# A change to a kernel

A Trainium2 kernel in raw Bass for eight cores. Each change is traced through the code before it is run; then its result is given, and at the end why.

## The inputs

From the reference program:

~~~python
kernel_name = 'mk_early_fusion_d1_tok_img256_r4_07d63d'
~~~

The reference program's inputs, by name, type and shape, before any split over the cores:

~~~text
x: float32 [8, 1, 1024, 64]
txt: float32 [8, 512, 64]
L0_tok_d_gamma_batched: float32 [1024, 1024]
L0_tok_Wq: float32 [64, 64]
L0_tok_bq: float32 [64]
L0_tok_Wk: float32 [64, 64]
L0_tok_bk: float32 [64]
L0_tok_Wv: float32 [64, 64]
L0_tok_bv: float32 [64]
L0_tok_Wo: float32 [64, 64]
L0_tok_bo: float32 [64]
L0_tok_prelu_a: float32 []
L0_attn_fw_norm: float32 [64]
L0_attn_fw_in_proj: float32 [256, 64]
L0_attn_fw_conv_w: float32 [128, 4]
L0_attn_fw_conv_b: float32 [128]
L0_attn_fw_x_proj: float32 [36, 128]
L0_attn_fw_dt_w: float32 [128, 4]
L0_attn_fw_dt_b: float32 [128]
L0_attn_fw_A_log: float32 [128, 16]
L0_attn_fw_D: float32 [128]
L0_attn_fw_out_proj: float32 [64, 128]
L0_attn_bw_norm: float32 [64]
L0_attn_bw_in_proj: float32 [256, 64]
L0_attn_bw_conv_w: float32 [128, 4]
L0_attn_bw_conv_b: float32 [128]
L0_attn_bw_x_proj: float32 [36, 128]
L0_attn_bw_dt_w: float32 [128, 4]
L0_attn_bw_dt_b: float32 [128]
L0_attn_bw_A_log: float32 [128, 16]
L0_attn_bw_D: float32 [128]
L0_attn_bw_out_proj: float32 [64, 128]
L0_ffn_attention_mask: float32 [8, 1, 1, 1024]
L0_ffn_wr: float32 [64, 1]
L0_ffn_br: float32 [1]
L0_ffn_w1: float32 [64, 256]
L0_ffn_b1: float32 [256]
L0_ffn_w2: float32 [256, 64]
L0_ffn_b2: float32 [64]
~~~

## The kernel

This version passes the check below. Parts that the changes do not touch are left out, as marked.

~~~python
from contextlib import ExitStack
import concourse.bass as bass
import concourse.mybir as mybir
from concourse.alu_op_type import AluOpType as ALU
F32 = mybir.dt.float32
BF16 = mybir.dt.bfloat16
ACT = mybir.ActivationFunctionType
AX_X = mybir.AxisListType.X
NCORES = 8
P = 128
DM = 64
TI, TX = 1024, 512
L = TI + TX
NT, NI = L // P, TI // P
DI = 128
NS = 16
RK = 4
CH = 512
NC = L // CH
TC = CH // P
HID = 4 * DM
KK = L // 2 - 1
EPS = 1e-5
TAPS = 4
UNITS = [(1, 2), (0, 0), (0, 1), (1, 1), (0, 2), (1, 0)]
NU = len(UNITS)
# ... lines 27 to 40 stand in the diff
def at_least(eng, sem, value):
    if value > 0:
        eng.wait_ge(sem, value)
def build(nc, T, out):
    with ExitStack() as ctx:
        def sb(name, shape, dt=F32):
            return ctx.enter_context(nc.sbuf_tensor(name, shape, dt))
        def sem(name):
            return ctx.enter_context(nc.semaphore(name))
        psum = ctx.enter_context(nc.psum_tensor("psum", [P, 8, 512], F32))
        bank = [psum[:, i, :] for i in range(8)]
        W = {}
        packs = {}
        for pname, pack in (("mix", PACK_MIX), ("ssm", PACK_SSM), ("ffn", PACK_FFN)):
            packs[pname] = sb(f"{pname}_weights", [P, width(pack)])
            o = 0
            for name, n in pack:
                W[name] = packs[pname][:, o:o + n]
                o += n
        ident = W["ident"]
# ... lines 61 to 68 stand in the diff
        q_ext = sb("q_ext", [P, TI])
        k_ext = sb("k_ext", [P, TI])
        v_all = sb("v_all", [P, NI, DM])
        mixed = sb("mixed", [P, 4, CH])
        r_t = sb("r_t", [P, 2, CH])
        y_bias = sb("y_bias", [P, TC, DM])
# ... lines 75 to 77 left out
        x_rms = sb("x_rms", [P, NC, TC, 2, DM])
        stat = sb("stat", [P, NC, 10, TC])
        S1, MEAN, VE, LOG, R0, NW, RSTD, VAR, RSTD2, R2 = range(10)
        x_pair = sb("x_pair", [P, L + 8])
        xc = sb("xc", [P, 2, L])
        sz = sb("sz", [P, 2, L])
# ... lines 84 to 107 stand in the diff
        stat3 = sb("stat3", [P, 10, NT])
        WT, Q = VAR, RSTD2
        row_sum = sb("row_sum", [P, 2, NT])
        threshold = sb("threshold", [P, NT])
        later = sb("later", [P, 1])
        ones_b = sb("ones_b", [P, P], BF16)
# ... lines 114 to 123 left out
        pick_done = sem("pick_filled")
        qk_mm, qk_copied = sem("qk_multiplied"), sem("qk_copied")
        v_mm = sem("v_multiplied")
        sc_mm, sc_mixed, ret_mm = sem("scores_multiplied"), sem("scores_mixed"), sem("retained_added")
# ... lines 128 to 131 left out
        xn_turned, xn_copied = sem("normed_turned"), sem("normed_copied")
        conv_mm, silu_done = sem("conv_multiplied"), sem("silu_done")
        raw_mm, rep_mm = sem("raw_delta_multiplied"), sem("bc_multiplied")
# ... lines 135 to 147 stand in the diff
        x_summed = sem("x_summed")
        turned3, xt_copied = sem("turned3"), sem("xl_turned_copied")
        row_mm, row_copied = sem("weight_row_multiplied"), sem("weight_row_copied")
# ... lines 151 to 157 left out
        def tiles(c):
            return slice(TC * c, TC * (c + 1))
        def cols(c):
            return slice(CH * c, CH * (c + 1))
# ... lines 162 to 183 stand in the diff
            other = c - 1 if d == 0 else c + 1
            return max(chunk_ready(x) for x in (c, other) if 0 <= x < NC)
        TURN_BANK = {0: 4, 1: 5, 2: 5}
# ... lines 187 to 193 stand in the diff
            sp.dma_start(packs["mix"][:, :], T["pack_mix"]).then_inc(mix_in, 16)
            for i in range(8):
                hh, s = i // 4, 2 * (i % 4)
# ... lines 197 to 213 stand in the diff
                    .then_inc(out_stored, 16)
            sp.wait_ge(out_stored, 32)
        @block.gpsimd
# ... lines 217 to 258 stand in the diff
            pool.wait_ge(x_summed, NC)
            pool.wait_ge(final, 5)
            g_.tensor_tensor(y_out[:, 0:TC, :], y_out[:, 0:TC, :], x_sum[:, 0:TC, :], ALU.add).then_inc(out_ready, 1)
        @block.scalar
        def _(act):
            a = nc.scalar
            act.dma_start(resid[:, NI:NT, :], T["txt"].rearrange("(t p) d -> p t d", p=P)).then_inc(txt_in, 16)
            act.dma_start(packs["ssm"][:, :], T["pack_ssm"]).then_inc(ssm_in, 16)
            act.dma_start(packs["ffn"][:, :], T["pack_ffn"]).then_inc(ffn_in, 16)
            nc.scalar.preload_act_table_set("natural_log_exp_and_others")
            for i in range(2):
                act.wait_ge(qk_mm, i + 1)
                a.activation(q_ext[:, cols(i)], bank[i][:, :], ACT.Copy)
                a.activation(k_ext[0:DM, cols(i)], bank[i][DM:P, :], ACT.Copy).then_inc(qk_copied, 1)
            act.wait_ge(v_mm, 1)
            a.activation(v_all[:, :, :], bank[2][:, :].rearrange("p (s d) -> p s d", s=NI), ACT.Copy).then_inc(qk_copied, 1)
            def retained(hh):
                act.wait_ge(ret_mm, NI * (hh + 1))
                a.activation(r_t[:, hh, :], bank[4 + hh][:, :], ACT.Copy).then_inc(ret_copied, 1)
            def roots(c):
                n = chunk_ready(c) - 1
                for k, (step, src) in enumerate(((6, VE), (13, R2))):
# ... lines 281 to 283 left out
                    a.activation(stat[:, c, R0, :], stat[:, c, LOG, :], ACT.Exp, scale=-0.5).then_inc(ln_exp, 1)
            def normed(c):
# ... lines 286 to 288 left out
                a.activation(x_pair[DM:P, 2 + CH * c:2 + CH * (c + 1)], bank[TURN_BANK[c]][DM:P, :], ACT.Copy).then_inc(xn_copied, 1)
            def silus(u):
                d, c = UNITS[u]
                act.wait_ge(conv_mm, 2 * u + 1)
                a.activation(xc[:, d, cols(c)], bank[CONV_BANK[u]][:, :], ACT.Silu, bias=W["conv_b"][:, d:d + 1]).then_inc(silu_done, 1)
                act.wait_ge(conv_mm, 2 * u + 2)
                a.activation(sz[:, d, cols(c)], bank[CONV_BANK[u] + 1][:, :], ACT.Silu).then_inc(silu_done, 1)
            def raw(u):
                d, _ = UNITS[u]
                act.wait_ge(raw_mm, u + 1)
# ... lines 299 to 337 stand in the diff
            retained(0)
            roots(0)
            retained(1)
# ... lines 341 to 345 left out
            for u in range(2, NU):
                silus(u)
            act.wait_ge(prep_v, 5)
# ... lines 349 to 356 stand in the diff
                a.activation(stat3[:, LOG, tiles(c)], stat3[:, VE, tiles(c)], ACT.Ln).then_inc(n3_log, 1)
                act.wait_ge(n3_log, m + 1)
                a.activation(stat3[:, R0, tiles(c)], stat3[:, LOG, tiles(c)], ACT.Exp, scale=-0.5).then_inc(n3_exp, 1)
            def turned(m):
                c = FINAL_ORDER[m]
                act.wait_ge(turned3, m + 1)
                for odd in range(2):
                    a.activation(xl_t[0:DM, cols(c)].rearrange("p (t o q) -> p t o q", o=2, q=P)[:, :, odd, :],
                                 SIDE[DM * odd:DM * (odd + 1), 0:2 * P].rearrange("p (t q) -> p t q", q=P),
                                 ACT.Copy).then_inc(xt_copied, 1)
            def weight_row(m):
# ... lines 368 to 387 stand in the diff
                    a.activation(hid[:, hg, cols(FINAL_ORDER[m])], bank[HID_BANKS[m] + hg][:, :], ACT.Gelu_apprx_tanh,
                                 bias=W["b_1"][:, hg:hg + 1]).then_inc(hid_done, 1)
            def ffn_out(m):
                c = FINAL_ORDER[m]
                act.wait_ge(ffn_mm, m + 1)
                for odd in range(2):
                    rows = slice(DM * odd, DM * (odd + 1))
# ... lines 395 to 414 left out
        def _(pe):
            t_ = nc.tensor
            def mm(o, lhsT, rhs, start=True, stop=True, **kw):
                return t_.matmul(o, lhsT, rhs, start=start, stop=stop, **kw)
# ... lines 419 to 421 left out
            for i in range(2):
                mm(bank[i][:, :], W["w_qk"], x_t[:, cols(i)]).then_inc(qk_mm, 1)
# ... lines 424 to 428 left out
            def score(j):
                hh, s = divmod(j, NI)
                at_least(pe, sc_mixed, j - 3)
                mm(bank[j % 4][:, :], k_ext[:, s * P:(s + 1) * P], q_ext[:, cols(hh)]).then_inc(sc_mm, 1)
            def retain(j):
                hh, s = divmod(j, NI)
                rows = slice(DM * (s % 2), DM * (s % 2) + DM)
                pe.wait_ge(sc_mixed, j + 1)
# ... lines 437 to 451 left out
            def conv(u):
# ... lines 453 to 456 left out
                at_least(pe, silu_done, 2 * max((w + 1 for w in range(u) if CONV_BANK[w] == CONV_BANK[u]), default=0))
                if 0 < CONV_BANK[u] + 1 < 4:
                    pe.wait_ge(sc_mixed, 2 * NI)
                mm(bank[CONV_BANK[u]][:, :], tap_w[:, d, 0, :], x_pair[:, o:o + CH], stop=False)
                mm(bank[CONV_BANK[u]][:, :], tap_w[:, d, 1, :], x_pair[:, o + 2:o + 2 + CH], start=False).then_inc(conv_mm, 1)
                mm(bank[CONV_BANK[u] + 1][:, :], gate_w[:, d, :], x_pair[:, at:at + CH]).then_inc(conv_mm, 1)
# ... lines 463 to 500 stand in the diff
                    if j % 2 == 0:
                        pe.wait_ge(gamma_in[j // 2], 16)
                    score(j)
# ... lines 504 to 518 left out
                if j == NI + 3:
                    mixer_out(0)
            mixer_out(1)
            turn(0)
            conv(1)
# ... lines 524 to 541 stand in the diff
                last.then_inc(turned3, 1)
            def router(m):
                pe.wait_ge(ffn_in, 16)
                pe.wait_ge(xt_copied, 2 * m + 2)
                mm(SIDE[:, :], W["w_r"], xl_t[:, cols(FINAL_ORDER[m])]).then_inc(row_mm, 1)
            def weight_columns(m):
                pe.wait_ge(row_copied, m + 1)
                for q in range(TC):
# ... lines 550 to 579 stand in the diff
                for hg in range(2):
                    mm(bank[HID_BANKS[m] + hg][:, :], W["w_1"][:, hg * P:(hg + 1) * P], xl_t[:, cols(FINAL_ORDER[m])])\
                        .then_inc(hid_mm, 1)
            def ffn_out(m):
                c = FINAL_ORDER[m]
                for hg in range(2):
                    pe.wait_ge(hid_done, 2 * m + hg + 1)
                    last = mm(bank[HID_BANKS[m]][:, :], W["w_2"][:, hg * P:(hg + 1) * P], hid[:, hg, cols(c)],
                              start=hg == 0, stop=hg == 1)
# ... lines 589 to 594 stand in the diff
            def ranks(k):
                j = COMPARE_ORDER[k]
                pe.wait_ge(compared, k + 1)
                for t in range(j, NT):
                    last = mm(bank[3][:, t:t + 1], higher[:, j, t * P:(t + 1) * P], ones_b[:, 0:1],
                              start=False, stop=k == NT - 1, skip_group_check=True)
# ... lines 601 to 622 left out
        def _(dve):
# ... lines 624 to 627 left out
            def mix(j):
# ... lines 629 to 632 left out
                v.tensor_tensor(mixed[:, j % 4, :], gamma[:, hh, s, :], bank[j % 4][:, :], ALU.mult).then_inc(sc_mixed, 1)
            def prelus(hh):
# ... lines 635 to 639 left out
                v.tensor_tensor(y_bias[:, :, :], y, bias, ALU.add).then_inc(prelu, 1)
                dve.wait_ge(prelu, n + 1)
                v.tensor_scalar(y_neg[:, :, :], y_bias[:, :, :], 0.0, W["slope"][:, 0:1], ALU.min, ALU.mult).then_inc(prelu, 1)
# ... lines 643 to 652 left out
            def norm(c):
# ... lines 654 to 676 left out
                for i, step in enumerate(steps):
# ... lines 678 to 680 left out
                    if i == 0 and c >= TI // CH:
                        dve.wait_ge(txt_in, 16)
                    if i == 6:
                        dve.wait_ge(ln_exp, 2 * n + 1)
                    if i == 14:
# ... lines 686 to 739 stand in the diff
                mix(j)
            dve.wait_ge(ssm_in, 16)
            for d in range(2):
                v.scalar_tensor_tensor(
                    tap_w[:, d, :, :],
                    W["in_x"][:, d * DI:(d + 1) * DI].rearrange("p (o c) -> p o c", o=1).to_broadcast([P, 2, DI]),
# ... lines 746 to 748 left out
                v.tensor_scalar(gate_w[:, d, :], W["in_z"][:, d * DI:(d + 1) * DI], W["norm"][:, d:d + 1], None,
                                ALU.mult).then_inc(prep_v, 1)
            dve.wait_ge(a_exp, 1)
            v.tensor_scalar(a_neg[:, :], a_neg[:, :], -1.0, None, ALU.mult).then_inc(prep_v, 1)
# ... lines 753 to 766 left out
            v.tensor_reduce(later[:, :], W["before"], AX_X, ALU.add).then_inc(thr, 1)
            dve.wait_ge(thr, 1)
            for j in range(NT):
                v.tensor_scalar(threshold[:, j:j + 1], later[:, :], -1.0, float(KK - (NT - 1 - j) * P),
                                ALU.mult, ALU.add).then_inc(thr, 1)
            v.memset(xl_t[DM:P, :], 1.0)
# ... lines 773 to 781 stand in the diff
                def st(k):
                    return stat3[:, k, tiles(c)]
                todo = [
                    lambda: v.tensor_reduce(st(S1), x, AX_X, ALU.add),
                    lambda: v.tensor_scalar(st(MEAN), st(S1), 1.0 / DM, None, ALU.mult),
                    lambda: v.tensor_tensor(y, x, over(st(MEAN), DM), ALU.subtract),
                    lambda: v.tensor_tensor(sq, y, y, ALU.mult),
                    lambda: v.tensor_reduce(st(VAR), sq, AX_X, ALU.add),
                    lambda: v.tensor_scalar(st(VE), st(VAR), 1.0 / DM, EPS, ALU.mult, ALU.add),
                    *newton(st, RSTD, VE),
                    lambda: v.tensor_tensor(y, y, over(st(RSTD), DM), ALU.mult),
                ]
                assert len(todo) == N3_OPS
                for i in steps:
                    at_least(dve, n3, N3_OPS * m + i)
                    if i == 0:
                        dve.wait_ge(added, max(k + 1 for k in range(NU) if UNITS[k][1] == c))
                    if i == 6:
                        dve.wait_ge(n3_exp, m + 1)
                    todo[i]().then_inc(n3, 1)
            def weight_column(m):
                dve.wait_ge(wcol_mm, m + 1)
                v.tensor_copy(stat3[:, WT, tiles(FINAL_ORDER[m])], SIDE[:, 0:TC]).then_inc(wcol_done, 1)
            def compare(j):
# ... lines 806 to 810 left out
                last = v.scalar_tensor_tensor(hi[:, lo:up], w_row[:, lo:up], w, W["before"], ALU.is_le, ALU.mult,
                                              accum_out=row_sum[:, 0, j:j + 1])
                if j < NT - 1:
                    last = v.tensor_scalar(hi[:, up:L], w_row[:, up:L], w, 0.0, ALU.is_le, ALU.add,
                                           accum_out=row_sum[:, 1, j:j + 1])
                last.then_inc(compared, 1)
            def last_gate():
                d, c = UNITS[NU - 1]
# ... lines 819 to 842 stand in the diff
            skip(NU - 1)
            last_gate()
# ... lines 845 to 858 left out
            dve.wait_ge(compared, NT)
            dve.wait_ge(thr, 1 + NT)
            q = st3(Q)
            v.tensor_tensor(q, row_sum[:, 0, :], threshold[:, :], ALU.add).then_inc(final, 1)
            dve.wait_ge(final, 1)
            v.tensor_tensor(q, q, row_sum[:, 1, :], ALU.add).then_inc(final, 1)
            dve.wait_ge(final, 2)
            dve.wait_ge(ranked, NT)
            v.tensor_tensor(q, bank[3][:, 0:NT], q, ALU.is_lt).then_inc(final, 1)
            dve.wait_ge(final, 3)
            v.tensor_tensor(q, q, st3(WT), ALU.mult).then_inc(final, 1)
            dve.wait_ge(final, 4)
            dve.wait_ge(y_turned, NC)
            for k, (lo, up) in enumerate(((0, 8), (8, NT))):
                v.tensor_tensor(y_out[:, lo:up, :], bank[4 + k][:, 0:(up - lo) * DM].rearrange("p (t d) -> p t d", d=DM),
                                over(q[:, lo:up], DM), ALU.mult).then_inc(final, 1)
            dve.wait_ge(final, 6)
            dve.wait_ge(x_summed, NC)
            v.tensor_tensor(y_out[:, TC:NT, :], y_out[:, TC:NT, :], x_sum[:, TC:NT, :], ALU.add).then_inc(final, 1)
def pack(layout, arrays):
    import numpy as np
    parts = []
# ... lines 881 to 883 left out
    return np.ascontiguousarray(np.concatenate(parts, axis=1))
def layouts(I):
# ... lines 886 to 890 left out
    def both(n):
        return [np.asarray(I[f"L0_attn_{d}_{n}"]) for d in ("fw", "bw")]
    def side(arrays):
        return np.concatenate(arrays, axis=1)
    def down(*arrays):
        return np.concatenate(arrays, axis=0)
# ... lines 897 to 903 stand in the diff
    A["w_o2"] = down(tok("Wo"), tok("Wo"))
    A["b_o"] = np.repeat(tok("bo")[None], P, axis=0)
    A["slope"] = np.repeat(tok("prelu_a").reshape(1, 1), P, axis=0)
    A["ident"] = eye
    A["in_x"] = side([down(w[0:DI].T, w[0:DI].T) for w in both("in_proj")])
    none = np.zeros((DM, DI), np.float32)
    A["in_z"] = side([down(none, w[DI:].T) if d == 0 else down(w[DI:].T, none) for d, w in enumerate(both("in_proj"))])
    taps = [w.T if d == 0 else w.T[::-1] for d, w in enumerate(both("conv_w"))]
# ... lines 912 to 925 stand in the diff
    A["b_2"] = col(np.concatenate([ffn("b2"), ffn("b2")]))
    A["w_r"] = np.repeat(down(ffn("wr"), ffn("br")[None]), P, axis=1)
    A["before"] = np.triu(np.ones((P, P), np.float32), 1)
    return {"pack_mix": pack(PACK_MIX, A), "pack_ssm": pack(PACK_SSM, A), "pack_ffn": pack(PACK_FFN, A)}
def kernel(**inputs):
# ... lines 931 to 938 left out
    T = {n: nc.dram_tensor(f"in_{n}", a.shape, F32, kind="ExternalInput").ap() for n, a in maps[0].items()}
# ... lines 940 to 944 left out
~~~

## The check

Each version is built for the chip and then run in the instruction-level simulator with its race detector on. The run must end, and the outputs must be finite and agree with the reference within bounds. A version can fail by a data race, a semaphore race, a deadlock, NaN or inf, wrong values, a read of memory that it has not written, or a refusal by the build. The simulator fills memory that was never written with NaN and refuses most reads of bytes that still belong to an earlier tile. The race detector takes semaphore waits and drains, with what follows from them, as order. Queue order serves between TensorE's matmuls and transposes, except in the row-tile case below; on another engine it does not order a compute instruction's write after an earlier compute instruction's read, whatever the distance. It also counts as data races, when nothing orders them, two engines on one PSUM bank and 32-partition quadrant, reads included; two matmuls from different row tiles of one tiling mode into one bank and quadrant; and two Pool instructions in which different Q7 cores both read or both write the same 16 partitions, the cores being counted from each operand's start partition. A wait on an engine's compute instruction covers its earlier compute instructions. Most reads of SBUF or PSUM bytes last written under another tensor's name are refused, padding included.

## Change 1, to the kernel above

~~~diff
--- before.py
+++ after.py
@@ -27,14 +27,11 @@
 NORM_ORDER = [2, 0, 1]
 FINAL_ORDER = [1, 2, 0]
 HID_BANKS, EARLY_RANKS = [0, 2, 0], 2
-GS = 4
-GC = 2
-NG = NS // GS
-SEG = CH + 1
+TPC, NSTRIP, PAIRS = 16, 4, 8
 PACK_MIX = [("w_qk", 2 * DM), ("w_v", DM), ("w_o2", DM), ("b_o", DM), ("slope", 1), ("ident", P)]
-PACK_SSM = [("in_x", 2 * DI), ("conv_w", 2 * 2 * DI), ("norm", 2), ("in_z", 2 * DI), ("bc_rep", 2 * 96),
-            ("xp_dt", 2 * DI), ("dt_w", 2 * DI), ("out_w", 2 * DM), ("a_log", 2 * NS), ("conv_b", 2),
-            ("dt_b", 2), ("skip_d", 2), ("fold", 32), ("part_mask", 2)]
+PACK_SSM = [("in_x", 2 * DI), ("conv_w", 2 * 2 * DI), ("norm", 2), ("in_z", 2 * DI), ("bc", 2 * 2 * NS),
+            ("xp_dt", 2 * DI), ("dt_w", 2 * DI), ("out_w", 2 * DM), ("a_log", 2 * TPC), ("conv_b", 2),
+            ("dt_b", 2), ("skip_d", 2), ("fold", 32), ("gather", 4 * 32)]
 PACK_FFN = [("w_1", HID), ("b_1", 2), ("w_2", 2 * P), ("b_2", 1), ("w_r", P), ("before", P)]
 def width(pack):
     return sum(n for _, n in pack)
@@ -61,8 +58,9 @@
         tap_w = sb("tap_w", [P, 2, 2, DI])
         gate_w = sb("gate_w", [P, 2, DI])
         delta_w = sb("delta_w", [DI, 2, DI])
-        a_neg = sb("a_neg", [DI, 2 * NS])
-        pick = sb("pick", [96, 2 * NS, P], BF16)
+        a_neg = sb("a_neg", [P, 2 * TPC])
+        pick = sb("pick", [P, 32, NS])
+        bc_w = sb("bc_w", [P, 2, 2, P])
         resid = sb("resid", [P, NT, DM])
         x_t = sb("x_t", [P, TI])
         gamma = sb("gamma", [P, 2, NI, CH])
@@ -84,24 +82,22 @@
         delta = sb("delta", [P, 2, CH])
         soft = sb("soft", [P, CH])
         du = sb("du", [P, 2, CH])
-        parts = sb("parts", [96, 2, CH], BF16)
-        high = sb("high", [96, 2, CH], BF16)
-        rest = sb("rest", [96, CH])
-        states = sb("states", [P, 3, 2, GS * SEG + 1])
-        decay, drive, h = (states[:, i, :, :] for i in range(3))
-        carry = sb("carry", [P, 2, NS])
-        c_all, y_part = (gamma[:, i, :, :].rearrange("p (s k) t -> p s k t", s=2) for i in range(2))
+        b_all = sb("b_all", [P, 2, CH])
+        c_all = sb("c_all", [P, 2, CH])
+        states = sb("states", [P, (TPC + 6) * CH])
+        h_back, drive = states[:, 0:TPC * CH], states[:, TPC * CH:(TPC + 6) * CH]
+        h = [gamma[:, :, :, :].rearrange("p h s t -> p (h s) t"),
+             h_back.rearrange("p (k t) -> p k t", k=TPC)]
+        drive = drive.rearrange("p (s i t) -> p s i t", s=3, i=2)
+        y_part = sb("y_part", [P, 4, 2, CH])
         y_gate = sb("y_gate", [P, CH])
-        c_row = sb("c_row", [2 * NS, 2, CH])
-        c_dram = nc.dram_tensor("c_rows", (NU, NS, CH), F32, kind="Internal").ap()
         def carve(flat, *sizes):
             at = [sum(sizes[:i]) for i in range(len(sizes))]
             return [flat[:, o:o + n] for o, n in zip(at, sizes)]
         hid, y_t = carve(gamma[:, :, :, :].rearrange("p h s t -> p (h s t)"), 2 * L, L // 2)
         w_row, xl_t = x_pair[:, 0:L], mixed[:, :, :].rearrange("p r t -> p (r t)")[:, 0:L]
         hid = hid.rearrange("p (g t) -> p g t", g=2)
-        higher, = carve(states[:, :, :, :].rearrange("p b s t -> p (b s t)"), NT * L // 2)
-        higher = higher.bitcast(BF16).rearrange("p (j t) -> p j t", j=NT)
+        higher = states[:, 0:NT * L // 2].bitcast(BF16).rearrange("p (j t) -> p j t", j=NT)
         xl, sq3 = (b[:, :, :, :].rearrange("p c t d -> p (c t) d") for b in (x_mid, x_sq))
         x_sum, y_out = (b.rearrange("p (t d) -> p t d", t=NT) for b in
                         carve(x_rms[:, :, :, :, :].rearrange("p c t a d -> p (c t a d)"), *[NT * DM] * 2))
@@ -135,13 +131,10 @@
         abs_done, relu_done = sem("abs_done"), sem("relu_done")
         sexp_done, slog_done = sem("soft_exp_done"), sem("soft_log_done")
         delta_done, du_done = sem("delta_done"), sem("du_done")
-        part1, rest_done, part2, parts_done = sem("part1"), sem("rest_done"), sem("part2"), sem("parts_done")
-        c_row_done, c_stored = sem("c_row_copied"), sem("c_row_stored")
-        c_in = [sem(f"c_in{i}") for i in range(2)]
-        b_mm, c_mm, c_copied = sem("b_spread"), sem("c_spread"), sem("c_copied")
+        b_copied, c_copied, c_mm = sem("b_copied"), sem("c_copied"), sem("c_multiplied")
+        dl_mm, du_mm = sem("delta_spread"), sem("du_spread")
         decay_done, drive_done = sem("decay_done"), sem("drive_done")
-        carry_in, scanned, carry_out = sem("carry_in"), sem("scanned"), sem("carry_out")
-        part_done, state_added = sem("c_product"), sem("state_added")
+        scanned, part_done, state_added = sem("scanned"), sem("c_product"), sem("state_added")
         skip_done, gated, out_mm, added = sem("skip_added"), sem("gated"), sem("out_multiplied"), sem("out_added")
         n3 = sem("norm3_step")
         n3_log, n3_exp = sem("norm3_log"), sem("norm3_exp")
@@ -162,22 +155,12 @@
         def over(ap, n):
             t = ap.shape[1]
             return ap.rearrange("p (t o) -> p t o", o=1).to_broadcast([P, t, n])
-        def seg_data(buf, slot):
-            return buf[:, slot, 1:1 + GS * SEG].rearrange("p (k t) -> p k t", k=GS)[:, :, 0:CH]
-        def seg_set(buf, slot, d):
-            o = 0 if d == 0 else SEG
-            if d == 0:
-                return buf[:, slot, 0:GS * SEG].rearrange("p (k t) -> p k t", k=GS)[:, :, 0:1]
-            return buf[:, slot, 1:1 + GS * SEG].rearrange("p (k t) -> p k t", k=GS)[:, :, CH:CH + 1]
-        def seg_end(buf, slot, d):
-            o = CH - 1 if d == 0 else 0
-            return buf[:, slot, 1:1 + GS * SEG].rearrange("p (k t) -> p k t", k=GS)[:, :, o:o + 1]
-        def seg_all(buf, slot, d):
-            if d == 0:
-                return buf[:, slot, 0:GS * SEG]
-            return buf[:, slot, GS * SEG:0:-1]
-        def group(u, g):
-            return NG * u + g
+        def pair(u, j):
+            return PAIRS * u + j
+        def unit_before(u):
+            d, c = UNITS[u]
+            before = c - 1 if d == 0 else c + 1
+            return UNITS.index((d, before)) if 0 <= before < NC else None
         def chunk_ready(c):
             return NORM_ORDER.index(c) + 1
         def needs(d, c):
@@ -187,7 +170,8 @@
         CONV_BANK = [6, 0, 2, 4, 6, 0]
         COMPARE_ORDER = [*range(TC, NT), *range(TC)]
         PRELU_OPS, LN_OPS, N3_OPS = 3, 20, 11
-        B_BANK, C_BANK, Y_BANK, SIDE = 0, bank[4], 5, bank[7]
+        DL_BANK, DU_BANK, Y_BANK, SIDE = 0, 4, bank[6], bank[7]
+        LAST_OUT = bank[5]
         @block.sync
         def _(sp):
             sp.dma_start(x_t[0:DM, :], T["x_t"]).then_inc(x_in, 16)
@@ -197,17 +181,6 @@
                 sp.dma_start(gamma[:, hh, s:s + 2, :],
                              T["gamma_t"][s * P:(s + 2) * P, cols(hh)].rearrange("(s p) t -> p s t", p=P))\
                     .then_inc(gamma_in[i], 16)
-            for u in range(NU):
-                sp.wait_ge(c_row_done, u + 1)
-                sp.dma_start(c_dram[u], c_row[NS:2 * NS, u % 2, :]).then_inc(c_stored, 16)
-                sp.wait_ge(c_stored, 16 * (u + 1))
-                for g in range(NG):
-                    G = group(u, g)
-                    at_least(sp, part_done, 2 * (G - 1))
-                    if G == 0:
-                        sp.wait_ge(sc_mixed, 2 * NI)
-                    rows = c_dram[u, GS * g + GC:GS * (g + 1), :].rearrange("(o k) t -> o k t", o=1)
-                    sp.dma_start(c_all[:, G % 2, GC:GS, :], rows.to_broadcast([P, GS - GC, CH])).then_inc(c_in[G % 2], 16)
             for lo, up, ready, value in ((TC, NT, final, 7), (0, TC, out_ready, 1)):
                 sp.wait_ge(ready, value)
                 sp.dma_start(out[lo * P:up * P, :].rearrange("(t p) d -> p t d", p=P), y_out[:, lo:up, :])\
@@ -217,42 +190,41 @@
         def _(pool):
             g_ = nc.gpsimd
             g_.memset(x_pair[:, :], 0.0)
-            g_.memset(decay[:, :, ::SEG], 0.0)
-            g_.memset(carry[:, :, :], 0.0)
             g_.memset(zero_b[:, :], 0.0)
             g_.memset(ones_b[:, :], 1.0).then_inc(pool_fills, 1)
-            def split(u):
-                pool.wait_ge(rest_done, u + 1)
-                g_.tensor_tensor(high[:, u % 2, :], rest[:, :], W["part_mask"][0:96, 1:2].to_broadcast([96, CH]),
-                                 ALU.mult).then_inc(part2, 1)
-                pool.wait_ge(part2, u + 1)
-                at_least(pool, c_mm, NG * GC * (u - 1))
-                at_least(pool, b_mm, NS * (u - 1))
-                g_.tensor_tensor(parts[:, u % 2, :], rest[:, :], high[:, u % 2, :], ALU.subtract).then_inc(parts_done, 1)
-            def c_product(u, g):
-                G = group(u, g)
-                pool.wait_ge(scanned, G + 1)
-                for i in range(2):
-                    two = slice(2 * i, 2 * i + 2)
-                    if i == 0:
-                        pool.wait_ge(c_copied, GC * (G + 1))
-                    else:
-                        pool.wait_ge(c_in[G % 2], 16 * (G // 2 + 1))
-                    at_least(pool, state_added, GS * (G - 2) + 2 * i + 2)
-                    g_.tensor_tensor(y_part[:, G % 2, two, :], seg_data(h, G % 2)[:, two, :], c_all[:, G % 2, two, :],
-                                     ALU.mult).then_inc(part_done, 1)
+            def finish_delta(u):
+                pool.wait_ge(slog_done, u + 1)
+                pool.wait_ge(relu_done, u + 1)
+                g_.tensor_tensor(delta[:, u % 2, :], delta[:, u % 2, :], soft[:, :], ALU.add).then_inc(delta_done, 1)
+            def delta_x(u):
+                d, c = UNITS[u]
+                pool.wait_ge(delta_done, u + 1)
+                pool.wait_ge(silu_done, 2 * u + 1)
+                at_least(pool, du_mm, 2 * pair(u - 1, 0))
+                g_.tensor_tensor(du[:, u % 2, :], delta[:, u % 2, :], xc[:, d, cols(c)], ALU.mult).then_inc(du_done, 1)
+            def c_product(u, j):
+                J, (d, _) = pair(u, j), UNITS[u]
+                pool.wait_ge(scanned, 2 * J + 2)
+                pool.wait_ge(c_copied, u + 1)
+                at_least(pool, state_added, 2 * (J - 3))
+                g_.tensor_tensor(y_part[:, J % 4, :, :], h[d][:, 2 * j:2 * j + 2, :],
+                                 c_all[:, u % 2, :].rearrange("p (o t) -> p o t", o=1).to_broadcast([P, 2, CH]),
+                                 ALU.mult).then_inc(part_done, 1)
             def gate(u):
                 d, c = UNITS[u]
                 pool.wait_ge(skip_done, u + 1)
                 g_.tensor_tensor(y_gate[:, :], y_gate[:, :], sz[:, d, cols(c)], ALU.mult).then_inc(gated, 1)
-            split(0)
+            finish_delta(0)
+            delta_x(0)
             for u in range(NU):
-                for g in range(NG):
-                    c_product(u, g)
-                    if g == 1 and u + 1 < NU:
-                        split(u + 1)
-                    if g == 2 and u > 0:
+                for j in range(PAIRS):
+                    c_product(u, j)
+                    if j == 2 and u + 1 < NU:
+                        finish_delta(u + 1)
+                    if j == 3 and u > 0:
                         gate(u - 1)
+                    if j == 4 and u + 1 < NU:
+                        delta_x(u + 1)
             for m, c in enumerate(FINAL_ORDER):
                 pool.wait_ge(n3, N3_OPS * (m + 1))
                 g_.tensor_tensor(x_sum[:, tiles(c), :], resid[:, tiles(c), :], xl[:, tiles(c), :], ALU.add).then_inc(x_summed, 1)
@@ -299,39 +271,40 @@
                 at_least(act, delta_done, u)
                 a.activation(soft[:, :], SIDE[:, :], ACT.Abs, bias=W["dt_b"][:, d:d + 1]).then_inc(abs_done, 1)
                 at_least(act, du_done, u - 1)
+                at_least(act, dl_mm, 2 * pair(u - 1, 0))
                 a.activation(delta[:, u % 2, :], SIDE[:, :], ACT.Relu, bias=W["dt_b"][:, d:d + 1]).then_inc(relu_done, 1)
             def softplus(u):
                 act.wait_ge(abs_done, u + 1)
                 a.activation(soft[:, :], soft[:, :], ACT.Exp, scale=-1.0).then_inc(sexp_done, 1)
                 act.wait_ge(sexp_done, u + 1)
                 a.activation(soft[:, :], soft[:, :], ACT.Ln, bias=1.0).then_inc(slog_done, 1)
-            def first_part(u):
+            def b_copy(u):
                 act.wait_ge(rep_mm, u + 1)
-                at_least(act, parts_done, u - 1)
-                at_least(act, c_stored, 16 * (u - 1))
-                a.activation(c_row[:, u % 2, :], SIDE[0:2 * NS, :], ACT.Copy).then_inc(c_row_done, 1)
-                a.activation(high[:, u % 2, :], SIDE[0:96, :], ACT.Copy, scale=W["part_mask"][0:96, 0:1]).then_inc(part1, 1)
-            def decays(u, g):
-                G, (d, _) = group(u, g), UNITS[u]
-                if g == 0:
-                    act.wait_ge(delta_done, u + 1)
-                at_least(act, scanned, G - 1)
-                for k in range(GS):
-                    n = GS * g + k
-                    a.activation(seg_data(decay, G % 2)[:, k, :], delta[:, u % 2, :], ACT.Exp,
-                                 scale=a_neg[:, d * NS + n:d * NS + n + 1]).then_inc(decay_done, 1)
-            def c_copies(u, g):
-                G = group(u, g)
-                at_least(act, part_done, 2 * (G - 2) + 1)
-                for k in range(GC):
-                    act.wait_ge(c_mm, GC * G + k + 1)
-                    a.activation(c_all[:, G % 2, k, :], C_BANK[:, :], ACT.Copy).then_inc(c_copied, 1)
+                at_least(act, drive_done, pair(u - 1, 0))
+                a.activation(b_all[:, u % 2, :], SIDE[:, :], ACT.Copy).then_inc(b_copied, 1)
+            def c_copy(u):
+                act.wait_ge(c_mm, u + 1)
+                at_least(act, part_done, pair(u - 1, 0))
+                a.activation(c_all[:, u % 2, :], SIDE[:, :], ACT.Copy).then_inc(c_copied, 1)
+            def decays(J):
+                u, j = divmod(J, PAIRS)
+                d, _ = UNITS[u]
+                for i in range(2):
+                    act.wait_ge(dl_mm, 2 * J + i + 1)
+                    o, n = bank[DL_BANK + 2 * (J % 2) + i], d * TPC + 2 * j + i
+                    a.activation(o[:, :], o[:, :], ACT.Exp, scale=a_neg[:, n:n + 1]).then_inc(decay_done, 1)
             act.wait_ge(pool_fills, 1)
             roots(2)
             normed(2)
             act.wait_ge(ssm_in, 16)
-            a.activation(pick[:, :, :], W["fold"][0:96, :].rearrange("p (m o) -> p m o", o=1).to_broadcast([96, 2 * NS, P]),
+            a.activation(pick[:, :, :], W["fold"].rearrange("p (m o) -> p m o", o=1).to_broadcast([P, 32, NS]),
                          ACT.Copy).then_inc(pick_done, 1)
+            for d in range(2):
+                for k in range(2):
+                    o = (2 * d + k) * NS
+                    a.activation(bc_w[:, d, k, :].rearrange("p (o n) -> p o n", o=8),
+                                 W["bc"][:, o:o + NS].rearrange("p (o n) -> p o n", o=1).to_broadcast([P, 8, NS]),
+                                 ACT.Copy).then_inc(pick_done, 1)
             a.activation(a_neg[:, :], W["a_log"], ACT.Exp).then_inc(a_exp, 1)
             act.wait_ge(prep_mm, 1)
             a.activation(delta_w[:, :, :], bank[7][:, 0:2 * DI].rearrange("p (d c) -> p d c", d=2), ACT.Copy).then_inc(prep_a, 1)
@@ -349,8 +322,10 @@
             nc.scalar.preload_act_table_set("natural_log_exp_and_others")
             raw(0)
             softplus(0)
-            first_part(0)
-            decays(0, 0)
+            b_copy(0)
+            c_copy(0)
+            decays(0)
+            decays(1)
             def root3(m):
                 c = FINAL_ORDER[m]
                 act.wait_ge(n3, N3_OPS * m + 6)
@@ -368,20 +343,20 @@
                 act.wait_ge(row_mm, m + 1)
                 a.activation(w_row[:, cols(FINAL_ORDER[m])], SIDE[:, :], ACT.Copy).then_inc(row_copied, 1)
             for u in range(NU):
-                for g in range(NG):
-                    if u == NU - 1 and g == 3:
+                for j in range(PAIRS):
+                    if u == NU - 1 and j == 6:
                         root3(0)
-                    if g + 1 < NG:
-                        decays(u, g + 1)
-                    elif u + 1 < NU:
-                        decays(u + 1, 0)
-                    c_copies(u, g)
+                    if pair(u, j) + 2 < NU * PAIRS:
+                        decays(pair(u, j) + 2)
                     if u + 1 < NU:
-                        if g == 0:
+                        if j == 0:
                             raw(u + 1)
+                        if j == 1:
                             softplus(u + 1)
-                        if g == 1:
-                            first_part(u + 1)
+                        if j == 2:
+                            b_copy(u + 1)
+                        if j == 3:
+                            c_copy(u + 1)
             def hidden(m):
                 for hg in range(2):
                     act.wait_ge(hid_mm, 2 * m + hg + 1)
@@ -463,38 +438,53 @@
             def raw_delta(u):
                 d, c = UNITS[u]
                 pe.wait_ge(silu_done, 2 * u + 1)
-                at_least(pe, rest_done, u)
+                at_least(pe, c_copied, u)
+                at_least(pe, added, u - 2)
                 mm(SIDE[:, :], delta_w[:, d, :], xc[:, d, cols(c)]).then_inc(raw_mm, 1)
-            def rep(u):
+            def b_rows(u):
                 d, c = UNITS[u]
                 pe.wait_ge(relu_done, u + 1)
-                mm(SIDE[0:96, :], W["bc_rep"][:, d * 96:(d + 1) * 96], xc[:, d, cols(c)]).then_inc(rep_mm, 1)
+                mm(SIDE[:, :], bc_w[:, d, 0, :], xc[:, d, cols(c)]).then_inc(rep_mm, 1)
+            def c_rows(u):
+                d, c = UNITS[u]
+                pe.wait_ge(b_copied, u + 1)
+                mm(SIDE[:, :], bc_w[:, d, 1, :], xc[:, d, cols(c)]).then_inc(c_mm, 1)
             def project(u):
                 d, _ = UNITS[u]
                 pe.wait_ge(gated, u + 1)
-                o = bank[Y_BANK + u % 2]
+                if u < NU - 1:
+                    pe.wait_ge(c_copied, min(u + 3, NU))
+                    o = SIDE
+                else:
+                    pe.wait_ge(drive_done, NU * PAIRS)
+                    o = LAST_OUT
                 for i in range(TC):
                     last = mm(o[:, i * DM:(i + 1) * DM], y_gate[:, i * P:(i + 1) * P], W["out_w"][:, d * DM:(d + 1) * DM])
                 last.then_inc(out_mm, 1)
-            def spread_b(i):
-                u, n = divmod(i, NS)
-                if n == 0:
-                    pe.wait_ge(parts_done, u + 1)
-                at_least(pe, drive_done, i // 2 - 1)
-                mm(bank[B_BANK + i % 4][:, :], pick[:, n, :], parts[:, u % 2, :]).then_inc(b_mm, 1)
-            def spread_c(G, k):
-                u, n = divmod(GS * G + k, NS)
-                at_least(pe, c_copied, GC * G + k)
-                mm(C_BANK[:, :], pick[:, NS + n, :], parts[:, u % 2, :]).then_inc(c_mm, 1)
-            def add_state(i):
-                u, n = divmod(i, NS)
-                G = i // GS
-                if n == 0:
-                    at_least(pe, added, u - 1)
-                if i % 2 == 0:
-                    pe.wait_ge(part_done, i // 2 + 1)
-                mm(bank[Y_BANK + u % 2][:, :], ident, y_part[:, G % 2, i % GS, :], start=n == 0, stop=n == NS - 1)\
-                    .then_inc(state_added, 1)
+            def strip(J, i):
+                return (2 * J + i) % NSTRIP
+            def spread(o, J, i, data):
+                k = 2 * (J % PAIRS) + i
+                rows = slice(32 * strip(J, i), 32 * strip(J, i) + 32)
+                kk = k // NSTRIP
+                return mm(o[:, :], pick[rows, 8 * kk:8 * kk + 8, :].rearrange("p m n -> p (m n)"), data[rows, :])
+            def spread_delta(J, i):
+                u = J // PAIRS
+                pe.wait_ge(delta_done, u + 1)
+                at_least(pe, scanned, 2 * (J - 2) + i + 1)
+                spread(bank[DL_BANK + 2 * (J % 2) + i], J, i, delta[:, u % 2, :]).then_inc(dl_mm, 1)
+            def spread_du(J, i):
+                u = J // PAIRS
+                pe.wait_ge(du_done, u + 1)
+                at_least(pe, drive_done, J)
+                spread(bank[DU_BANK + i], J, i, du[:, u % 2, :]).then_inc(du_mm, 1)
+            def add_state(J, i):
+                u, j = divmod(J, PAIRS)
+                kk, s = (2 * j + i) // NSTRIP, strip(J, i)
+                at_least(pe, skip_done, u)
+                pe.wait_ge(part_done, J + 1)
+                mm(Y_BANK[32 * s:32 * s + 32, :], W["gather"][:, 32 * kk:32 * kk + 32], y_part[:, J % 4, i, :],
+                   start=kk == 0, stop=kk == 3).then_inc(state_added, 1)
             LAST = 2 * NI + 2
             for j in range(LAST):
                 if j < 2 * NI:
@@ -524,18 +514,26 @@
             turn(1)
             for u in range(2, NU):
                 conv(u)
+            pe.wait_ge(pick_done, 5)
             pe.wait_ge(silu_done, 2 * 5)
             raw_delta(0)
-            rep(0)
-            pe.wait_ge(pick_done, 1)
+            b_rows(0)
+            c_rows(0)
             pe.wait_ge(silu_done, 2 * NU)
-            for i in range(4):
-                spread_b(i)
+            for i in range(2):
+                spread_delta(0, i)
+            for i in range(2):
+                spread_du(0, i)
+            for i in range(2):
+                spread_delta(1, i)
+            for J in (1, 2):
+                for i in range(2):
+                    spread_du(J, i)
             def turn3(m):
                 c = FINAL_ORDER[m]
                 pe.wait_ge(n3, N3_OPS * (m + 1))
                 at_least(pe, wcol_done, m)
-                pe.wait_ge(rest_done, NU)
+                pe.wait_ge(added, NU - 1)
                 for q in range(2):
                     t = TC * c + 2 * q
                     last = t_.transpose(SIDE[:, q * P:(q + 1) * P], xl[:, t:t + 2, :].rearrange("p t d -> p (t d)"), ident)
@@ -550,30 +548,33 @@
                     t = TC * FINAL_ORDER[m] + q
                     last = t_.transpose(SIDE[:, q:q + P], w_row[:, t * P:(t + 1) * P], ident)
                 last.then_inc(wcol_mm, 1)
-            LAG = 7
-            for i in range(NU * NS + LAG):
-                if i < NU * NS:
-                    u, n = divmod(i, NS)
-                    if n % GS % 2 == 0:
-                        spread_c(i // GS, n % GS // 2)
-                    if i + 4 < NU * NS:
-                        spread_b(i + 4)
-                    if n == 0 and u + 1 < NU:
+            END = NU * PAIRS
+            for J in range(END):
+                u, j = divmod(J, PAIRS)
+                if J + 2 < END:
+                    for i in range(2):
+                        spread_delta(J + 2, i)
+                        if J + 3 < END:
+                            spread_du(J + 3, i)
+                if J % 2 == 0 and J > 0:
+                    for k in (J - 2, J - 1):
+                        for i in range(2):
+                            add_state(k, i)
+                if u + 1 < NU:
+                    if j == 0:
                         raw_delta(u + 1)
-                    if n == 4 and u + 1 < NU:
-                        rep(u + 1)
-                    if n == 2 and u > 1:
-                        project(u - 2)
-                if i == NU * NS + 2:
-                    turn3(0)
-                if i == NU * NS + 3:
-                    project(NU - 2)
-                if i == NU * NS + 4:
-                    router(0)
-                if i == NU * NS + 6:
-                    weight_columns(0)
-                if i >= LAG:
-                    add_state(i - LAG)
+                    if j == 1:
+                        b_rows(u + 1)
+                    if j == 2:
+                        c_rows(u + 1)
+                if j == 5 and u > 0:
+                    project(u - 1)
+            for k in (END - 2, END - 1):
+                for i in range(2):
+                    add_state(k, i)
+            turn3(0)
+            router(0)
+            weight_columns(0)
             def hidden(m):
                 at_least(pe, y_t_done, m - 1)
                 at_least(pe, hid_done, 2 * (m - 1))
@@ -589,6 +590,7 @@
                 last.then_inc(ffn_mm, 1)
             def turn_out(m):
                 pe.wait_ge(y_t_done, m + 1)
+                pe.wait_ge(added, NU)
                 for t in range(TC * FINAL_ORDER[m], TC * (FINAL_ORDER[m] + 1), 2):
                     last = t_.transpose(bank[4 + t // 8][:, t % 8 * DM:(t % 8 + 2) * DM], y_t[:, t * DM:(t + 2) * DM], ident)
                 last.then_inc(y_turned, 1)
@@ -686,54 +688,40 @@
                         dve.wait_ge(ln_exp, 2 * n + 2)
                     step().then_inc(ln, 1)
                     yield i
-            def finish_delta(u):
-                dve.wait_ge(slog_done, u + 1)
-                dve.wait_ge(relu_done, u + 1)
-                v.tensor_tensor(delta[:, u % 2, :], delta[:, u % 2, :], soft[:, :], ALU.add).then_inc(delta_done, 1)
-            def delta_x(u):
+            def products(J):
+                u = J // PAIRS
+                dve.wait_ge(b_copied, u + 1)
+                dve.wait_ge(du_mm, 2 * J + 2)
+                at_least(dve, scanned, 2 * (J - 2))
+                v.tensor_tensor(drive[:, J % 3, :, :], psum[:, DU_BANK:DU_BANK + 2, :],
+                                b_all[:, u % 2, :].rearrange("p (o t) -> p o t", o=1).to_broadcast([P, 2, CH]),
+                                ALU.mult).then_inc(drive_done, 1)
+            def scans(J):
+                u, j = divmod(J, PAIRS)
                 d, c = UNITS[u]
-                dve.wait_ge(delta_done, u + 1)
-                dve.wait_ge(silu_done, 2 * u + 1)
-                v.tensor_tensor(du[:, u % 2, :], delta[:, u % 2, :], xc[:, d, cols(c)], ALU.mult).then_inc(du_done, 1)
-            def less_first(u):
-                dve.wait_ge(part1, u + 1)
-                at_least(dve, parts_done, u)
-                v.tensor_tensor(rest[:, :], SIDE[0:96, :], high[:, u % 2, :], ALU.subtract).then_inc(rest_done, 1)
-            def products(u, g):
-                G = group(u, g)
-                for i in range(GS // 2):
-                    dve.wait_ge(du_done, u + 1)
-                    dve.wait_ge(b_mm, GS * G + 2 * i + 2)
-                    v.tensor_tensor(seg_data(drive, G % 2)[:, 2 * i:2 * i + 2, :],
-                                    du[:, u % 2, :].rearrange("p (o t) -> p o t", o=1).to_broadcast([P, 2, CH]),
-                                    psum[:, B_BANK + 2 * i:B_BANK + 2 * i + 2, :], ALU.mult).then_inc(drive_done, 1)
-            def scan(u, g):
-                G, (d, c) = group(u, g), UNITS[u]
-                before = c - 1 if d == 0 else c + 1
-                if 0 <= before < NC:
-                    dve.wait_ge(carry_out, group(UNITS.index((d, before)), g) + 1)
-                left = carry[:, d, GS * g:GS * (g + 1)].rearrange("p (k o) -> p k o", o=1)
-                v.tensor_copy(seg_set(drive, G % 2, d), left).then_inc(carry_in, 1)
-                dve.wait_ge(carry_in, G + 1)
-                dve.wait_ge(drive_done, GS // 2 * (G + 1))
-                dve.wait_ge(decay_done, GS * (G + 1))
-                at_least(dve, part_done, 2 * (G - 1))
-                v.tensor_tensor_scan(seg_all(h, G % 2, d), seg_all(decay, G % 2, d), seg_all(drive, G % 2, d),
-                                     0.0, ALU.mult, ALU.add).then_inc(scanned, 1)
-                dve.wait_ge(scanned, G + 1)
-                v.tensor_copy(left, seg_end(h, G % 2, d)).then_inc(carry_out, 1)
+                before = unit_before(u)
+                way, end = (slice(None), CH - 1) if d == 0 else (slice(None, None, -1), 0)
+                for i in range(2):
+                    o = h[d][:, 2 * j + i, :]
+                    if before is not None:
+                        dve.wait_ge(scanned, 2 * pair(before, j) + i + 1)
+                        dve.wait_ge(part_done, pair(before, j) + 1)
+                    dve.wait_ge(drive_done, J + 1)
+                    dve.wait_ge(decay_done, 2 * J + i + 1)
+                    v.tensor_tensor_scan(o[:, way], bank[DL_BANK + 2 * (J % 2) + i][:, way], drive[:, J % 3, i, way],
+                                         0.0 if before is None else o[:, end:end + 1], ALU.mult, ALU.add).then_inc(scanned, 1)
             def skip(u):
                 d, c = UNITS[u]
-                dve.wait_ge(state_added, NS * (u + 1))
+                dve.wait_ge(state_added, TPC * (u + 1))
                 at_least(dve, out_mm, u)
-                v.scalar_tensor_tensor(y_gate[:, :], xc[:, d, cols(c)], W["skip_d"][:, d:d + 1], bank[Y_BANK + u % 2][:, :],
+                v.scalar_tensor_tensor(y_gate[:, :], xc[:, d, cols(c)], W["skip_d"][:, d:d + 1], Y_BANK[:, :],
                                        ALU.mult, ALU.add).then_inc(skip_done, 1)
             def add_out(u):
                 _, c = UNITS[u]
                 dve.wait_ge(out_mm, u + 1)
                 at_least(dve, added, u)
-                x = resid[:, tiles(c), :]
-                v.tensor_tensor(x, x, bank[Y_BANK + u % 2][:, 0:TC * DM].rearrange("p (t d) -> p t d", t=TC), ALU.add).then_inc(added, 1)
+                x, o = resid[:, tiles(c), :], SIDE if u < NU - 1 else LAST_OUT
+                v.tensor_tensor(x, x, o[:, 0:TC * DM].rearrange("p (t d) -> p t d", t=TC), ALU.add).then_inc(added, 1)
             for _ in norm(2):
                 pass
             for j in range(3):
@@ -773,9 +761,6 @@
             dve.wait_ge(ln, LN_OPS * NC)
             dve.wait_ge(pool_fills, 1)
             dve.wait_ge(prep_v, 5)
-            finish_delta(0)
-            delta_x(0)
-            less_first(0)
             def norm3(m, steps):
                 c = FINAL_ORDER[m]
                 x, y, sq = resid[:, tiles(c), :], xl[:, tiles(c), :], sq3[:, tiles(c), :]
@@ -819,24 +804,21 @@
                 dve.wait_ge(skip_done, NU)
                 v.tensor_tensor(y_gate[:, :], y_gate[:, :], sz[:, d, cols(c)], ALU.mult).then_inc(gated, 1)
             BEFORE_ROOT, AFTER_ROOT = range(6), range(6, N3_OPS)
-            for u in range(NU):
-                for g in range(NG):
-                    products(u, g)
-                    if g == 2 and u + 1 < NU:
-                        less_first(u + 1)
-                    if g == 2 and u > 0:
-                        skip(u - 1)
-                    if u == NU - 1 and g == 3:
-                        norm3(0, AFTER_ROOT)
-                    scan(u, g)
-                    if g == 0 and u > 1:
-                        add_out(u - 2)
-                    if g == 1 and u + 1 < NU:
-                        finish_delta(u + 1)
-                        delta_x(u + 1)
-                    if u == NU - 1 and g == 1:
-                        norm3(0, BEFORE_ROOT)
-            add_out(NU - 2)
+            END = NU * PAIRS
+            products(0)
+            for J in range(END):
+                u, j = divmod(J, PAIRS)
+                if J + 1 < END:
+                    products(J + 1)
+                if u == NU - 1 and j == 7:
+                    norm3(0, AFTER_ROOT)
+                scans(J)
+                if u > 0 and j == 2:
+                    skip(u - 1)
+                if u > 0 and j == 6:
+                    add_out(u - 1)
+                if u == NU - 1 and j == 5:
+                    norm3(0, BEFORE_ROOT)
             norm3(1, BEFORE_ROOT)
             weight_column(0)
             norm3(1, AFTER_ROOT)
@@ -897,7 +879,7 @@
     def col(a):
         return a.reshape(-1, 1)
     eye = np.eye(P, dtype=np.float32)
-    rows = np.arange(96)
+    rows = np.arange(P)
     A = {}
     A["w_qk"] = down(side([tok("Wq"), tok("Wk")]), side([tok("bq")[None], tok("bk")[None]]))
     A["w_v"] = down(tok("Wv"), tok("bv")[None])
@@ -912,14 +894,14 @@
     A["conv_w"] = side([down(np.repeat(t[2 * p][None], DM, axis=0), np.repeat(t[2 * p + 1][None], DM, axis=0))
                         for t in taps for p in range(2)])
     A["norm"] = side([down(col(w), col(w)) for w in both("norm")])
-    A["bc_rep"] = side([side([w[RK:].T] * 3) for w in both("x_proj")])
+    A["bc"] = side([w[RK:].T for w in both("x_proj")])
     A["xp_dt"] = side([w[0:RK] for w in both("x_proj")])
     A["dt_w"] = side([w.T for w in both("dt_w")])
     A["out_w"] = side([w.T for w in both("out_proj")])
-    A["a_log"] = side(both("A_log"))
+    A["a_log"] = side([a.reshape(NSTRIP, 4, 8, NS).transpose(2, 3, 1, 0).reshape(P, TPC) for a in both("A_log")])
     A["conv_b"], A["dt_b"], A["skip_d"] = (side([col(w) for w in both(n)]) for n in ("conv_b", "dt_b", "D"))
     A["fold"] = (rows[:, None] % 32 == np.arange(32)[None]).astype(np.float32)
-    A["part_mask"] = np.stack([rows >= 32, rows >= 64], axis=1).astype(np.float32)
+    A["gather"] = (np.arange(4 * 32)[None] % 32 == 8 * (np.arange(4 * 32)[None] // 32) + rows[:, None] // NS).astype(np.float32)
     A["w_1"] = ffn("w1")
     A["b_1"] = ffn("b1").reshape(2, P).T
     A["w_2"] = side([w for half in ffn("w2").reshape(2, P, DM) for w in (half, half)])
~~~

### Trace

1. Hunks in order.
 - Constants: the 4-state groups become TPC=16, NSTRIP=4, PAIRS=8; `bc_rep` becomes `bc`, `part_mask` becomes `gather`.
 - SBUF: `a_neg` and `pick` reshaped; `bc_w`, `b_all`, `c_all`, `y_part` new; `states` is 22×512; `h[0]` lies on `gamma`, `h[1]` on `states`; `parts`, `high`, `rest`, `carry`, `c_row`, `c_dram` go.
 - Semaphores: split and carry ones go; `b_copied`, `dl_mm`, `du_mm` come.
 - Banks: delta spread 0-3, du spread 4-5, Y 6, SIDE 7, last output 5.
 - Sync: the C round trip through DRAM goes. Pool: delta, du, C product, gate. ACT: B and C copies, decay in PSUM. PE: row-tiled spreads, column-tiled gather. DVE: products, scans, skip, add_out.
 - Host: `a_log`, `bc`, `fold`, `gather`.

2. Layout. `fold[p,m]` is 1 where p%32==m, so `pick[rows, 8*kk:8*kk+8,:]` on strip s puts data row 32s+8kk+m on output partitions 16m..16m+15. `bc_w` repeats 16 columns 8 times, so partition 16m+n holds B[n] or C[n]; offset `(2*d+k)*NS` fits the 32 columns per direction. `a_log` becomes (m,n,kk,strip), column 4kk+strip=k, which matches `n = d*TPC + 2*j + i`. `gather` block kk maps row p to 8kk+p//16, written at partition 32s: channel 32s+8kk+m again. The values agree.

3. Space. In fp32 words per partition: packs 449+1928+771=3148; prepared weights 2080; resid, x_t, gamma 9984; q, k, v 2560; mixed, r_t, y_bias 3328; x_rms, stat, x_pair 3200; xc, sz 6144; delta, soft, du 2560; b_all, c_all 2048; states 11264; y_part 4096; y_gate 512; stat3 through ones_b 221. That is 51145 words. Lines 75-77 are left out; `y_neg`, `x_mid`, `x_sq` by their use take 256+768+768=1792. The sum is 52937 words, 211748 bytes, against about 212,800 (about 208 KiB). About 1,100 bytes remain for `zero_b` (its line is left out) and padding. A 256-byte `zero_b` fits; the margin is thin but not exceeded by anything printed.

4. Row tiles. Do two strips hit one bank? Delta: bank 2*(J%2)+i, strip (2J+i)%4, so bank b always takes strip b. Du: bank 4 takes strip 0 at J=0 and strip 2 at J=1. `at_least(pe, drive_done, J)` makes J=1 wait for products(0), which waited `du_mm` 2. Ordered by semaphore, as the Trainium skill's PSUM page demands of different row tiles.

5. Gather accumulation. For j=0, i=0,1 start quadrants 0,1; j=1 starts 2,3; j=2 continues 0,1 with kk=1. Four groups are open in bank 6, each in its own quadrant. The Trainium skill (PSUM page) says `first_mm` clears bank × written quadrants, so none clears another. K is 128 throughout, so there are no differing row tiles. Next unit: `at_least(pe, skip_done, u)` precedes its first `start`, so the DVE read of bank 6 is over.

6. Delta banks. PE waits `scanned` 2(J-2)+i+1, ACT waits `dl_mm` 2J+i+1, DVE waits `decay_done` 2J+i+1. J=0: 1 and 2; J=20: dl_mm 41, 42; J=47: 95, 96. A bank passes PE → ACT → DVE → PE. The fp32 in-place Exp is a legal PSUM write. The scan has one PSUM tensor and one SBUF tensor, with an SBUF pointer scalar, all starting at partition 0.

7. Carried state. Unit 2 (0,1) follows unit 1 (0,0); unit 3 (1,1) follows unit 0; unit 4 follows 2; unit 5 follows 3. The scan takes `o[:, end:end+1]`, column 511 forward or 0 backward, both the last written of the preceding unit, and that same column is written last now. Waits `scanned 2*pair(before,j)+i+1` and `part_done pair(before,j)+1` cover the earlier write and the Pool read. Units 0 and 1 use 0.0, so unwritten bytes are not read. Does unit 1 overwrite `gamma` behind DVE's own mix reads? conv(1) waits `sc_mixed` 2*NI, and its result reaches DVE through silu, the spreads and `decay_done`; closed.

8. Ring slots. Drive J%3: products(3) waits `scanned` 2, so scans(0) is done. y_part J%4: c_product(4) waits `state_added` 2, so pair 0 is read. b_all: b_copy(2) waits `drive_done` 8, which covers unit 0. c_all: c_copy(2) waits `part_done` 8. delta: raw(2) waits `dl_mm` 16 and `du_done` 1. du: delta_x(2) waits `du_mm` 16. soft: raw(u) waits `delta_done` u. Each overwrite has its reader covered.

9. SIDE. In unit u: raw_delta(u+1) waits `c_copied` u+1 and `added` u-1; b_rows waits `relu_done`, which also covers the Abs read; c_rows waits `b_copied`; project(u-1) waits `c_copied` u+2; add_out(u-1) reads, and the next raw_delta waits `added` u. For u=5, project(4) waits min(7,6)=6, already reached in unit 4. turn3(0) waits `added` 5. No overlap. First use: conv(4) holds banks 6 and 7, and `silu_done` 10 covers both reads.

10. Deadlock, start. PE: raw_delta(0), b_rows, c_rows, delta(0), du(0), delta(1), then du(1) waits `drive_done` 1 = products(0); du(2) waits 2 = products(1), the first act of DVE J=0. Loop J=0: delta(2,0) waits scans(0), du(3) waits products(2) in DVE J=1, whose du(2) is issued. Runs on.

11. Deadlock, unit edge u=1 (J=8). PE: delta(10) waits scans(8), du(11) waits products(10), then add_state(6,7) waits `part_done` 8. DVE J=10: products(11), scans(10), skip(0) waits `state_added` 16, given at PE J=8. PE J=10: delta(12) needs scans(10), before skip; du(13) needs products(12) in DVE J=11, after skip but with its needs issued; add_state(8) then finds `skip_done` 1. PE J=13: du(16) needs `du_done` 3, from Pool after c_product(12), which needs `state_added` 18, given at J=10. add_out(0) at DVE J=14 needs project(0) at PE J=13; products(15) comes before it. No circle.

12. Tail. norm3(0) after J=45 needs `added` 4, add_out(3) in unit 4. root3(0) at ACT j=6 has no decay behind it that is needed. add_state(46,47) waits `part_done` 48, so later banks 0-3 and `higher` over `states` follow the last scan and Pool read through turned3, row and wcol. `higher` takes 9216 of 11264 words, same tensor. project(5) uses bank 5 after `drive_done` 48; turn_out waits `added` NU. The calls of project(5), add_out(5) and turn_out stand in left-out lines, so their relative order is not shown.

13. New names. `pick_done` reaches 1+4=5, and PE waits 5 before `bc_w` and `pick`. `a_neg` is negated under prep_v, which ACT waits at 5 before decays. Removed memsets fed only removed buffers. Operands starting at partition 96 on PE are a tile position the Trainium skill's tensor engine page lists. Full-range reversed slices give 511 down to 0.

14. Weighing: no fault was found. The riskiest new access is the changing row tile in banks 4 and 5, closed by `at_least(pe, drive_done, J)`. Residual doubt lies in the thin SBUF margin and the left-out tail. The forecast is a pass.

Verdict before the run: it passes the check (chance of passing: 77 in 100).

### Result

The version passed the check. It also gave the right result on a Trainium2 chip.

## Why change 1 passed

A near version failed with a data race:

~~~text
RaceCondition: Single-core race (core 0)
WRITE(states) without proper synchronization with prior op READ(states) which is DVE instruction #107, but this WRITE is only synchronized with DVE instructions through #106.
Prior Instruction I-2209 : DVE TensorScalarPtr wait:S[decay_done]>=1 out=[dt.float32@states_set+511:[[10240, 128], [-1, 512]]] in=[dt.float32@psum_set+511:[[4096, 128], [-1, 512]], 0, dt.float32@states_set+8703:[[10240, 128], [-1, 512]]] op0=AluOpType.mult reverse0=False op1=AluOpType.add reverse1=False apply_transpose=False is_tensor_scalar_addr=False is_scalar_tensor_tensor=True is_tensor_tensor_scan=True negate_second_output=False  update:S[scanned]++1
[cut]
~~~

From that version to this one:

~~~diff
--- before.py
+++ after.py
@@ -85,9 +85,9 @@
         b_all = sb("b_all", [P, 2, CH])
         c_all = sb("c_all", [P, 2, CH])
-        states = sb("states", [P, (TPC + 4) * CH])
-        h_back, drive = states[:, 0:TPC * CH], states[:, TPC * CH:(TPC + 4) * CH]
+        states = sb("states", [P, (TPC + 6) * CH])
+        h_back, drive = states[:, 0:TPC * CH], states[:, TPC * CH:(TPC + 6) * CH]
         h = [gamma[:, :, :, :].rearrange("p h s t -> p (h s) t"),
              h_back.rearrange("p (k t) -> p k t", k=TPC)]
-        drive = drive.rearrange("p (s i t) -> p s i t", s=2, i=2)
+        drive = drive.rearrange("p (s i t) -> p s i t", s=3, i=2)
         y_part = sb("y_part", [P, 4, 2, CH])
         y_gate = sb("y_gate", [P, CH])
@@ -440,5 +440,5 @@
                 pe.wait_ge(silu_done, 2 * u + 1)
                 at_least(pe, c_copied, u)
-                at_least(pe, added, u - 1)
+                at_least(pe, added, u - 2)
                 mm(SIDE[:, :], delta_w[:, d, :], xc[:, d, cols(c)]).then_inc(raw_mm, 1)
             def b_rows(u):
@@ -693,5 +693,6 @@
                 dve.wait_ge(b_copied, u + 1)
                 dve.wait_ge(du_mm, 2 * J + 2)
-                v.tensor_tensor(drive[:, J % 2, :, :], psum[:, DU_BANK:DU_BANK + 2, :],
+                at_least(dve, scanned, 2 * (J - 2))
+                v.tensor_tensor(drive[:, J % 3, :, :], psum[:, DU_BANK:DU_BANK + 2, :],
                                 b_all[:, u % 2, :].rearrange("p (o t) -> p o t", o=1).to_broadcast([P, 2, CH]),
                                 ALU.mult).then_inc(drive_done, 1)
@@ -708,5 +709,5 @@
                     dve.wait_ge(drive_done, J + 1)
                     dve.wait_ge(decay_done, 2 * J + i + 1)
-                    v.tensor_tensor_scan(o[:, way], bank[DL_BANK + 2 * (J % 2) + i][:, way], drive[:, J % 2, i, way],
+                    v.tensor_tensor_scan(o[:, way], bank[DL_BANK + 2 * (J % 2) + i][:, way], drive[:, J % 3, i, way],
                                          0.0 if before is None else o[:, end:end + 1], ALU.mult, ALU.add).then_inc(scanned, 1)
             def skip(u):
~~~

The weakest place is the `drive` ring inside `states`: DVE writes it in `products` and reads it in `scans`, and the check does not let DVE's queue order a write after an earlier read. In this version `products(J)` rewrites the slot read by `scans(J-3)`, and `at_least(dve, scanned, 2 * (J - 2))` covers both of that pair's scans: J=3 waits for 2, J=47 for 90.

The near version had `drive[:, J % 2, :, :]` and no `scanned` wait. Its message names the read: a backward scan waiting `decay_done` 1 and reading `states` from 8703 = 8192 + 511. That is `scans(0)`, i=0, slot 0. The writer is cut, but it can only be `products(2)`, also slot 0: the next write there, `products(4)`, waits through PE for `drive_done` 4, which lies past the scan. Its `du_mm` 6 comes from `spread_du(2, ...)`, which waits `drive_done` 2, i.e. `products(1)`. That fits "only synchronized with DVE instructions through #106", with the scan as #107: the chain through PE stops one instruction short. The deciding rule comes from the check and the message. The third slot lets `products(J+1)` stay ahead of `scans(J)` while waiting only for pair J-2. The diff's `added` line is apart from this race, since it only loosens a wait: with `u - 1`, `raw_delta(2)` at PE J=8 would wait for `added` 1, which needs `project(0)` at PE J=13.

The trace in hindsight. Step 8 decided it: "Drive J%3: products(3) waits `scanned` 2, so scans(0) is done" is the very pair class the near version lost. Step 14 ranked the row tiles of banks 4 and 5 as riskiest; that access is closed by `drive_done` as step 4 says, while the near run broke in the ring. The SBUF sum in step 3 recounts to 52937 words and about 1,100 bytes left, but rested on left-out lines for `y_neg`, `x_mid`, `x_sq` and `zero_b`. Step 12 left open the order of the last `project`, `add_out` and `turn_out` calls. The pass settles that the space fits and that this tail order works.

To carry over. When a change puts a ring buffer's producer and consumer on the same non-TensorE engine, check that each overwrite stands behind an explicit drain or waits, directly or through another engine, for a semaphore raised by the last read of that slot or by a later compute instruction of that engine. A chain through another engine covers only what that chain itself waited for.
